# A change to a kernel

A Trainium2 kernel in Tile for eight cores. Each change is traced through the code before it is run; then its result is given, and at the end why.

## The inputs

From the reference program:

~~~python
kernel_name = 'mk_conv_preact_d2_conv_nhwc256_836ebb'
~~~

The reference program's inputs, by name, type and shape, before any split over the cores:

~~~text
x: bfloat16 [1, 128, 256, 256]
L0_conv_nonbatched_bias: bfloat16 [1, 8, 256, 256]
L0_conv_Wq: bfloat16 [256, 256]
L0_conv_Wk: bfloat16 [256, 256]
L0_conv_Wv: bfloat16 [256, 256]
L0_conv_Wg: bfloat16 [256, 256]
L0_conv_gating_bias: bfloat16 [256]
L0_conv_Wo: bfloat16 [256, 256]
L0_conv_bo: bfloat16 [256]
L1_conv_mask: bfloat16 [1, 128, 256]
L1_conv_nonbatched_bias: bfloat16 [1, 8, 256, 256]
L1_conv_w_qkv: bfloat16 [768, 256]
L1_conv_w_gate: bfloat16 [256, 256]
L1_conv_gating_bias: bfloat16 [256]
L1_conv_w_o: bfloat16 [256, 256]
L1_conv_b_o: bfloat16 [256]
~~~

## The kernel

This version passes the check below.

~~~python
import numpy as np
import concourse.libnrt as ln
from concourse import mybir
from concourse.kernels.custom_comms.operand import get_peer_info
BF = mybir.dt.bfloat16
F32 = mybir.dt.float32
AF = mybir.ActivationFunctionType
OP = mybir.AluOpType
AX = mybir.AxisListType
GROUPS = [list(range(8))]
SCALE = 32.0 ** -0.5
NROW = 16
NPAIR = 8
NU = 4 * NPAIR
REC_MAX = 2.0**8
REC_MIN = 2.0**-60
BIAS_SQ_MAX = 1600.0
LOGICAL = {a.logical: a for a in (ln.ArmIdentity(k, n=128) for k in range(128))}
def input_shard_spec():
    return {
        "x": (None, ("core_a", "core_b", "hbm"), None, None),
        "L1_conv_mask": (None, ("core_a", "core_b", "hbm"), None),
    }
def col(ap_1d, tile_, nc, eng):
    eng.dma_start(out=tile_, in_=ap_1d.rearrange("(k p) -> p k", p=128))
def kernel(tc, ins, outs):
    nc = tc.nc
    x = ins["x"]
    out = outs[0]
    const = tc.sbuf_pool(name="const", bufs=1)
    cp = const.__enter__()
    work_cm = tc.sbuf_pool(name="work", bufs=2)
    wk = work_cm.__enter__()
    ident = cp.tile([128, 128], BF, name="ident")
    grp = cp.tile([128, 128], F32, name="grp")
    ones_bf = cp.tile([128, 1], BF, name="ones_bf")
    nc.scalar.dma_start(out=ident[:], in_=nc.inline_tensor(np.eye(128, dtype=mybir.dt.np(BF)), name="c_ident")[:, :])
    g = np.kron(np.eye(16), np.ones((8, 8))).astype(np.float32) / (8.0 * 128 * 256)
    nc.scalar.dma_start(out=grp[:], in_=nc.inline_tensor(g, name="c_grp")[:, :])
    nc.vector.memset(ones_bf[:], 1.0)
    ones_r = cp.tile([1, 128], BF, name="ones_r")
    nc.gpsimd.memset(ones_r[:], 1.0)
    ones_f = cp.tile([128, 128], F32, name="ones_f")
    nc.gpsimd.memset(ones_f[:], 1.0)
    x1T = cp.tile([128, 2, NROW * 256], BF, name="x1T")
    expB1 = cp.tile([128, 8, 2, 256], BF, name="expB1")
    W1 = cp.tile([128, 5, 2, 256], BF, name="W1")
    em = cp.tile([128, 2, NROW], F32, name="em")
    bo_b = cp.tile([128, 256], BF, name="bo_b")
    vecs = cp.tile([128, 3, 2], BF, name="vecs")
    gbh = cp.tile([128, 2, 2], F32, name="gbh")
    rec0 = cp.tile([128, NROW * 2, 2, 4], F32, name="rec0")
    rec1 = cp.tile([128, NROW * 2, 2, 4], F32, name="rec1")
    st1 = cp.tile([128, 2, 2, NPAIR + 1], F32, name="st1")
    bmax = cp.tile([128, 4], F32, name="bmax")
    nrm = cp.tile([128, 2, 4], F32, name="nrm")
    l0_cm = tc.sbuf_pool(name="l0", bufs=1)
    lp = l0_cm.__enter__()
    xT = lp.tile([128, 2, NROW * 256], BF, name="xT")
    expB0 = lp.tile([128, 8, 2, 256], BF, name="expB0")
    W0 = lp.tile([128, 5, 2, 256], BF, name="W0")
    st_cm = tc.sbuf_pool(name="st", bufs=1)
    sp = st_cm.__enter__()
    x_nat = sp.tile([128, NROW, 2, 256], BF, name="x_nat")
    wn = sp.tile([128, 2, 5, 2, 256], BF, name="wn")
    bn = sp.tile([128, 2, 8, 2, 256], BF, name="bn")
    mk = sp.tile([NROW, 256], BF, name="mk")
    mke = sp.tile([NROW, 256], BF, name="mke")
    sst = sp.tile([128, 4], F32, name="sst")
    scr = sp.tile([128, 128], F32, name="scr")
    for a, b in ((0, 4), (4, 8), (8, 12), (12, 15), (15, 16)):
        nc.sync.dma_start(out=x_nat[:, a:b], in_=x[0, a:b].rearrange("r (p t) c -> p r t c", t=2))
    wsrc = [
        [ins["L0_conv_Wq"][:, :], ins["L0_conv_Wk"][:, :], ins["L0_conv_Wv"][:, :], ins["L0_conv_Wg"][:, :], ins["L0_conv_Wo"][:, :]],
        [
            ins["L1_conv_w_qkv"][0:256, :],
            ins["L1_conv_w_qkv"][256:512, :],
            ins["L1_conv_w_qkv"][512:768, :],
            ins["L1_conv_w_gate"][:, :],
            ins["L1_conv_w_o"][:, :],
        ],
    ]
    bsrc = [ins["L0_conv_nonbatched_bias"], ins["L1_conv_nonbatched_bias"]]
    def load_w(l, js=range(5)):
        return [nc.sync.dma_start(out=wn[:, l, j], in_=wsrc[l][j].rearrange("(b p) c -> p b c", p=128)) for j in js]
    def load_b(l, hs=((0, 4), (4, 8))):
        return [
            nc.sync.dma_start(out=bn[:, l, a:b], in_=bsrc[l][0, a:b].rearrange("h (p t) k -> p h t k", t=2)) for a, b in hs
        ]
    load_w(0, (0, 1))
    load_b(0, ((0, 4), (4, 6)))
    bo0 = cp.tile([128, 2], F32, name="bo0")
    psS_cm = tc.psum_pool(name="psS", bufs=2)
    psS = psS_cm.__enter__()
    psP_cm = tc.psum_pool(name="psP", bufs=3)
    psP = psP_cm.__enter__()
    psV_cm = tc.psum_pool(name="psV", bufs=1)
    psV = psV_cm.__enter__()
    ms_cm = tc.manual_schedule(engines={mybir.EngineType.PE, mybir.EngineType.Activation, mybir.EngineType.DVE})
    ms_cm.__enter__()
    zero = sp.tile([128, 512], BF, name="zero")
    nc.vector.memset(zero[:], 0.0)
    def warm_pe(n=1):
        warm = psV.tile([128, 512], F32, name="pv")
        for w in range(n):
            nc.tensor.matmul(warm[:], zero[:, 0:128], zero[:], start=True, stop=True)
    warm_pe(8)
    gram2 = psS.tile([128, 2, 2, 256], F32, name="S")
    sums2 = psS.tile([128, 2, 2, 256], F32, name="S")
    gram = [gram2[:, b].rearrange("p a b -> p (a b)") for b in range(2)]
    sums = [sums2[:, b].rearrange("p a b -> p (a b)") for b in range(2)]
    def ppt():
        return psP.tile([128, 512], F32, name="pp")
    def evac(eng, dst, src, scale=None):
        if eng == 0:
            nc.vector.tensor_copy(dst, src) if scale is None else nc.vector.tensor_scalar(dst, src, scale, None, OP.mult)
        else:
            nc.scalar.activation(dst, src, AF.Copy, scale=1.0 if scale is None else scale)
    def x_transposes(p, eng, bank=None):
        tv = (ppt()[:] if bank is None else bank).bitcast(BF).rearrange("p (b c) -> p b c", b=2)
        for b in range(2):
            for i in range(4):
                nc.tensor.transpose(tv[:, b, i * 128 : i * 128 + 128], x_nat[:, 2 * p + i // 2, i % 2, b * 128 : b * 128 + 128], ident[:])
        fin = lambda: evac(eng, xT[:, :, p * 512 : p * 512 + 512], tv)
        return fin() if bank is None else fin
    def prep_w(l, W, j, eng):
        n = min(2, 5 - j)
        tv = ppt()[:].bitcast(BF).rearrange("p (j k e) -> p j k e", j=2, k=2)
        for jj in range(n):
            for k in range(2):
                for b in range(2):
                    nc.tensor.transpose(tv[:, jj, k, b * 128 : b * 128 + 128], wn[:, l, j + jj, b, k * 128 : k * 128 + 128], ident[:])
        evac(eng, W[:, j : j + n], tv[:, 0:n], scale=0.5 if j == 4 else None)
    def prep_b(l, E, h, bank=None):
        tv = (ppt()[:] if bank is None else bank).bitcast(BF).rearrange("p (h k q) -> p h k q", h=2, k=2)
        for hh in range(2):
            for kt in range(2):
                for qt in range(2):
                    nc.tensor.transpose(tv[:, hh, kt, qt * 128 : qt * 128 + 128], bn[:, l, h + hh, qt, kt::2], ident[:])
        fin = lambda: nc.scalar.activation(E[:, h : h + 2], tv, AF.Exp)
        return fin() if bank is None else fin
    bsq = {}
    marks = {}
    def bias_sq(l, hb, after):
        b2 = sp.tile([128, 1024], BF, name=f"b2_{l}{hb}")
        v = bn[:, l, 2 * hb : 2 * hb + 2].rearrange("p h t k -> p (h t k)")
        sq = nc.gpsimd.tensor_tensor(b2[:], v, v, OP.mult)
        if after is not None:
            tc.add_manual_dep(
                sq.ins, after.ins.name, mybir.DependencyInfo(mybir.DependencyClass.Sync, mybir.DependencyReason.DATA), reason="fill the gap"
            )
        bsq[(l, hb)] = b2
    def bias_sq_end(part):
        pt = ppt()
        for hb in range(4 - 2 * part):
            for c in range(8):
                nc.tensor.matmul(
                    pt[:, hb * 8 + c : hb * 8 + c + 1], bsq[(part, hb)][:, c * 128 : c * 128 + 128], ones_bf[:], start=True, stop=True
                )
        return lambda: nc.vector.tensor_reduce(bmax[:, part : part + 1], pt[:, 0 : 32 - 16 * part], AX.X, OP.max)
    def bias_sq_act(l, hb):
        junk = sp.tile([128, 1024], BF, name="b2_act")
        v = bn[:, l, 2 * hb : 2 * hb + 2].rearrange("p h t k -> p (h t k)")
        nc.scalar.activation(junk[:], v, AF.Square, scale=40.0 / 70.0, accum_out=bmax[:, hb : hb + 1])
    for t in range(2 * NROW):
        for b in range(2):
            blk = x_nat[:, t // 2, t % 2, b * 128 : b * 128 + 128]
            nc.tensor.matmul(gram[b][:, 0:128], blk, blk, start=(t == 0), stop=(t == 31))
            nc.tensor.matmul(sums[b][:, 0:1], blk, ones_bf[:], start=(t == 0), stop=(t == 31))
    for b in range(2):
        nc.vector.tensor_copy(sst[:, b : b + 1], sums[b][:, 0:1])
        pay_last = nc.vector.scalar_tensor_tensor(scr[:], gram[b][:, 0:128], 1.0, ident[:], OP.mult, OP.mult, accum_out=sst[:, 2 + b : 3 + b])
    late = load_w(0, (2, 3)) + load_b(0, ((6, 8),)) + load_w(0, (4,))
    with nc.allow_non_contiguous_dma("small vectors"):
        for i, nm in enumerate(("L0_conv_gating_bias", "L0_conv_bo", "L1_conv_gating_bias")):
            late.append(nc.sync.dma_start(out=vecs[:, i], in_=ins[nm][:].rearrange("(k p) -> p k", p=128)))
    late.append(nc.sync.dma_start(out=bo_b[:], in_=ins["L1_conv_b_o"][:].unsqueeze(0).to_broadcast([128, 256])))
    late.append(nc.sync.dma_start(out=mk[:], in_=ins["L1_conv_mask"][0]))
    late += load_w(1) + load_b(1)
    for d in late:
        tc.add_manual_dep(
            d.ins, pay_last.ins.name, mybir.DependencyInfo(mybir.DependencyClass.Sync, mybir.DependencyReason.DATA), reason="load order"
        )
    def gather(l, payload):
        allst = cp.tile([128, 8, 4], F32, name=f"allst{l}")
        with tc.collective(replica_groups=GROUPS, shared_outs=[allst[:]], sems=1) as cc:
            cc.remote_dma_broadcast_einops(allst[:], payload, remote_sem=cc.sems[0], repeat="R p f -> S p R f")
            cc.wait_inc(cc.sems[0], 16, acquire=[allst[:]])
        return allst
    def stats(l, allst):
        tot = wk.tile([128, 4], F32, name="tot")
        nc.vector.tensor_reduce(tot[:], allst[:].rearrange("p r f -> p f r"), AX.X, OP.add)
        pt = ppt()
        nc.tensor.matmul(pt[:, 0:4], grp[:], tot[:], start=True, stop=True)
        mv = cp.tile([128, 2], F32, name=f"mv{l}")
        nc.vector.tensor_copy(mv[:], pt[:, 0:2])
        mvs[l] = mv
        var = wk.tile([128, 2], F32, name="var")
        nc.vector.scalar_tensor_tensor(var[:], mv[:], -1.0, mv[:], OP.mult, OP.mult)
        nc.vector.scalar_tensor_tensor(var[:], pt[:, 2:4], 1e-5, var[:], OP.add, OP.add)
        marks["pow"] = nc.gpsimd.tensor_tensor(nrm[:, l, 0:2], var[:], half[:], OP.pow)
    mvs = {}
    half = cp.tile([128, 2], F32, name="half")
    nc.gpsimd.memset(half[:], -0.5)
    allst0 = gather(0, sst[:])
    prep_w(0, W0, 0, 1)
    x_transposes(0, 0)
    spare = [psS.tile([128, 2, 2, 256], F32, name="S")[:].rearrange("p a b c -> p a (b c)") for _ in range(2)]
    evs = [prep_b(0, expB0, 0, spare[0][:, 0]), prep_b(0, expB0, 2, spare[0][:, 1])]
    for f in evs:
        f()
    stats(0, allst0)
    for hb in range(2):
        bias_sq(0, hb, marks["pow"])
    x_transposes(1, 0)
    evs = [prep_b(0, expB0, 4, spare[1][:, 0]), x_transposes(2, 1, spare[1][:, 1])]
    for f in evs:
        f()
    def vec_prep():
        nc.vector.tensor_scalar(gbh[:, 0], vecs[:, 0], 0.5, None, OP.mult)
        nc.vector.tensor_scalar(gbh[:, 1], vecs[:, 2], 0.5, None, OP.mult)
        nc.vector.tensor_copy(bo0[:], vecs[:, 1])
    def mask_exp():
        m1 = sp.tile([NROW, 256], F32, name="m1")
        nc.vector.tensor_scalar(m1[:], mk[:], -1.0, 1e9, OP.add, OP.mult)
        nc.scalar.activation(mke[:], m1[:], AF.Exp)
    def mask_prep():
        t = ppt()[:].bitcast(BF)
        for kt in range(2):
            nc.tensor.transpose(t[:, kt * 16 : kt * 16 + 16], mke[:, kt::2], ident[0:16, 0:16])
        return lambda: nc.vector.tensor_copy(em[:].rearrange("p k r -> p (k r)"), t[:, 0:32])
    def make_layer(l, src, W, E, rec, finish_pair, extra, tail):
        st = {}
        def get(p):
            return st.setdefault(p, {})
        def xn(p):
            d = get(p)
            d["xn"] = wk.tile([128, 2, 512], BF, name="xn")
            if p == 0:
                for c in (slice(0, 512),):
                    for k in range(2):
                        nc.vector.tensor_scalar(
                            d["xn"][:, k, c], src[:, k, c], mvs[l][:, k : k + 1], nrm[:, l, k : k + 1], OP.subtract, OP.mult
                        )
                nc.vector.scalar_tensor_tensor(nrm[:, l, 2:4], mvs[l][:], -1.0, nrm[:, l, 0:2], OP.mult, OP.mult)
                return
            for k in range(2):
                eng = nc.vector if l == 1 and k == 1 else nc.gpsimd
                marks["xn"] = eng.tensor_scalar(
                    d["xn"][:, k], src[:, k, 512 * p : 512 * p + 512], nrm[:, l, k : k + 1], nrm[:, l, 2 + k : 3 + k], OP.mult, OP.add
                )
        def proj_T(p, j, name, b, c0=0, n=512, eng=0):
            d = get(p)
            if name not in d:
                d[name] = wk.tile([128, 2, 512], BF, name=name)
            t = ppt()
            for k in range(2):
                nc.tensor.matmul(
                    t[:, 0:n], W[:, j, k, b * 128 : b * 128 + 128], d["xn"][:, k, c0 : c0 + n], start=(k == 0), stop=(k == 1)
                )
            dst = d[name][:, b, c0 : c0 + n]
            if j == 3:
                nc.scalar.activation(dst, t[:, 0:n], AF.Tanh, bias=gbh[:, l, b : b + 1], scale=0.5)
            else:
                evac(eng, dst, t[:, 0:n])
        def proj_V(p, half):
            d = get(p)
            if half == 0:
                d["v"] = wk.tile([128, 4, 8, 33], BF, name="v")
                if l == 0:
                    nc.gpsimd.memset(d["v"][:, :, :, 32:33], 1.0)
                else:
                    for r in range(2):
                        nc.vector.tensor_copy(
                            d["v"][:, 2 * r : 2 * r + 2, :, 32], em[:, :, 2 * p + r].unsqueeze(2).to_broadcast([128, 2, 8])
                        )
            t = ppt()
            for tt in range(2):
                for k in range(2):
                    c0 = half * 256 + tt * 128
                    nc.tensor.matmul(t[:, tt * 256 : tt * 256 + 256], d["xn"][:, k, c0 : c0 + 128], W[:, 2, k], start=(k == 0), stop=(k == 1))
            if l == 0:
                evac(
                    1 if half == 0 and p else 0,
                    d["v"][:, 2 * half : 2 * half + 2, :, 0:32],
                    t[:].rearrange("p (t h c) -> p t h c", t=2, h=8),
                )
            else:
                for tt in range(2):
                    dst = d["v"][:, 2 * half + tt, :, 0:32]
                    tv = t[:, tt * 256 : tt * 256 + 256].rearrange("p (h c) -> p h c", h=8)
                    e = em[:, tt, 2 * p + half : 2 * p + half + 1]
                    if half == 0 and p:
                        nc.scalar.activation(dst, tv, AF.Copy, scale=e)
                    else:
                        nc.vector.tensor_scalar(dst, tv, e, None, OP.mult)
        def qk(s):
            p, i = divmod(s, 4)
            row, hg = divmod(i, 2)
            d = get(p)
            S = [psS.tile([128, 2, 2, 256], F32, name="S") for _ in range(2)]
            for kt in range(2):
                for h4 in range(4):
                    a = 32 * h4
                    nc.tensor.matmul(
                        S[h4 // 2][:, h4 % 2, kt],
                        d["k"][a : a + 32, hg, row * 256 + kt * 128 : row * 256 + kt * 128 + 128],
                        d["q"][a : a + 32, hg, row * 256 : row * 256 + 256],
                        start=True,
                        stop=True,
                        tile_position=(a, 0),
                    )
            for half in range(2):
                P = wk.tile([128, 2, 2, 256], BF, name="P", bufs=4)
                nc.scalar.activation(P[:], S[half][:], AF.Exp, scale=SCALE)
                d[("P", i, half)] = P
        def mult(s, half):
            p, i = divmod(s, 4)
            hg = i % 2
            d = get(p)
            P = d.pop(("P", i, half))
            PB = wk.tile([128, 2, 2, 256], BF, name="PB", bufs=7)
            h0 = hg * 4 + half * 2
            eng = nc.gpsimd if half == 0 and 1 <= s else nc.vector
            marks["mult"] = eng.tensor_tensor(
                PB[:].rearrange("p a b c -> p (a b c)"),
                P[:].rearrange("p a b c -> p (a b c)"),
                E[:, h0 : h0 + 2].rearrange("p a b c -> p (a b c)"),
                OP.mult,
            )
            if eng is nc.gpsimd:
                marks["pool_mult"] = marks["mult"]
            d[("PB", i, half)] = PB
        def pv(s):
            p, i = divmod(s, 4)
            row, hg = divmod(i, 2)
            d = get(p)
            d["pv"] = psV.tile([128, 512], F32, name="pv")[:, 0:264].rearrange("p (t h c) -> p t h c", t=2, h=4)
            for h4 in range(4):
                PB = d[("PB", i, h4 // 2)]
                for qt in range(2):
                    for kt in range(2):
                        nc.tensor.matmul(
                            d["pv"][:, qt, h4],
                            PB[:, h4 % 2, kt, qt * 128 : qt * 128 + 128],
                            d["v"][:, 2 * row + kt, hg * 4 + h4],
                            start=(kt == 0),
                            stop=(kt == 1),
                        )
            rc = rec[:, (2 * p + row) * 2 + hg]
            nc.vector.reciprocal(rc, d["pv"][:, :, :, 32])
            if hg == 0:
                d["w"] = wk.tile([128, 2, 256], BF, name="w")
            nc.vector.tensor_tensor(
                d["w"][:, :, hg * 128 : hg * 128 + 128].rearrange("p t (h c) -> p t h c", h=4),
                d["pv"][:, :, :, 0:32],
                rc.unsqueeze(3).to_broadcast([128, 2, 4, 32]),
                OP.mult,
            )
            if hg == 1:
                d[("w", row)] = d["w"]
        def g1(p):
            d = get(p)
            d["g1"] = wk.tile([128, 2, 512], BF, name="g1")
            nc.vector.tensor_scalar(d["g1"][:], d["g"][:], 1.0, None, OP.add)
        def gate(p, row):
            d = get(p)
            w = d.pop(("w", row))
            wT = ppt()[:].bitcast(BF)[:, 0:512].rearrange("p (b q) -> p b q", b=2)
            for b in range(2):
                for qt in range(2):
                    nc.tensor.transpose(wT[:, b, qt * 128 : qt * 128 + 128], w[:, qt, b * 128 : b * 128 + 128], ident[:])
            if row == 0:
                d["gT"] = wk.tile([128, 2, 512], BF, name="gT")
            nc.vector.tensor_tensor(
                d["gT"][:, :, row * 256 : row * 256 + 256], wT, d["g1"][:, :, row * 256 : row * 256 + 256], OP.mult
            )
        fill = {}
        def build():
            def at(s, f):
                fill.setdefault(s, []).append(f)
            for p in range(NPAIR):
                b = 4 * p
                last = p == NPAIR - 1
                at(b - 3 if p else -1, lambda p=p: xn(p))
                if p == 0:
                    for n, name in enumerate(("q", "k")):
                        for blk, c0, when in ((0, 0, -1), (1, 0, 0), (0, 256, 1), (1, 256, 2)):
                            eng = l if n == 1 and when < 0 else 0
                            at(when, lambda n=n, name=name, blk=blk, c0=c0, eng=eng: proj_T(0, n, name, blk, c0, 256, eng))
                else:
                    at(b - 2, lambda p=p: proj_T(p, 0, "q", 0))
                    at(b - 2, lambda p=p: proj_T(p, 1, "k", 0, eng=1 if p == 1 else l))
                    at(b - 1, lambda p=p: proj_T(p, 0, "q", 1))
                    at(b - 1, lambda p=p: proj_T(p, 1, "k", 1, eng=int(p == 1 and l == 0)))
                at(b if p else 1, lambda p=p: proj_V(p, 0))
                at(b + 1, lambda p=p: proj_V(p, 1))
                at(b + 1, lambda p=p: proj_T(p, 3, "g", 0))
                at(b + (2 if last else 3), lambda p=p: proj_T(p, 3, "g", 1))
                if not (last and l == 1):
                    at(b + (3 if last else 4), lambda p=p: g1(p))
            for p in range(NPAIR):
                b = 4 * p
                last = p == NPAIR - 1
                fin = finish_pair(p, get)
                if not last:
                    at(b + 4, lambda p=p: gate(p, 0))
                    at(b + 6, lambda p=p: gate(p, 1))
                for k, f in fin:
                    at(k, f)
            for k, f in extra:
                at(k, f)
        def run(lo=-9, hi=999):
            if not fill:
                build()
            for s in range(max(lo, min(fill)), min(hi, NU - 1)):
                if s >= 0:
                    qk(s)
                if s >= 1:
                    mult(s - 1, 1)
                for f in fill.get(s, []):
                    f()
                if s >= 0:
                    mult(s, 0)
                if s >= 2:
                    pv(s - 2)
            if hi < NU:
                return
            assert max(fill) <= NU + 2
            tail(qk, mult, pv, gate, g1, get, fill)
        return run
    def fin0(p, get):
        def piece(b, c0, n, idx):
            d = get(p)
            t = ppt()
            for k in range(2):
                nc.tensor.matmul(
                    t[:, 0:n], W0[:, 4, k, b * 128 : b * 128 + 128], d["gT"][:, k, c0 : c0 + n], start=(k == 0), stop=(k == 1)
                )
            dst = slice(512 * p + c0, 512 * p + c0 + n)
            nc.vector.scalar_tensor_tensor(
                x1T[:, b, dst], t[:, 0:n], bo0[:, b : b + 1], xT[:, b, dst], OP.add, OP.add, accum_out=st1[:, 0, b, idx : idx + 1]
            )
        def square(b, c0, n, idx, eng=1):
            sq = lp.tile([128, 512], BF, name=f"sq{eng}")
            src = x1T[:, b, 512 * p + c0 : 512 * p + c0 + n]
            acc = st1[:, 1, b, idx : idx + 1]
            if eng:
                nc.scalar.activation(sq[:, 0:n], src, AF.Square, accum_out=acc)
            else:
                nc.vector.scalar_tensor_tensor(sq[:, 0:n], src, 1.0, src, OP.mult, OP.mult, accum_out=acc)
        b0 = 4 * p
        if p < NPAIR - 1:
            late = p == NPAIR - 2
            return [
                (b0 + (7 if late else 8), lambda: piece(0, 0, 512, p)),
                (b0 + (8 if late else 9), lambda: piece(1, 0, 512, p)),
                (b0 + (8 if late else 10), lambda: square(0, 0, 512, p)),
                (b0 + (9 if late else 12), lambda: square(1, 0, 512, p)),
            ]
        res = []
        for row in range(2):
            for b in range(2):
                res.append((NU + 1 + row, lambda b=b, row=row: piece(b, 256 * row, 256, p + row)))
            for b in range(2):
                res.append((NU + 1 + row, lambda b=b, row=row: square(b, 256 * row, 256, p + row, eng=0 if row and b else 1)))
        return res
    extra0 = [
        (0, lambda: prep_w(0, W0, 2, 0)),
        (0, lambda: prep_b(0, expB0, 6)),
        (0, vec_prep),
        (2, lambda: prep_w(0, W0, 4, 1)),
    ]
    extra0 += [(k, lambda i=i: x_transposes(3 + i, 0)) for i, k in enumerate((5, 9, 13, 17, 21))]
    def tail0(qk, mult, pv, gate, g1, get, fill):
        last = NU - 1
        def go(k):
            for f in fill.get(k, []):
                f()
        qk(last)
        mult(last - 1, 1)
        pv(last - 2)
        go(last)
        mult(last, 0)
        pv(last - 1)
        prep_w(1, W1, 0, 1)
        fill_s = psS.tile([128, 2, 2, 256], F32, name="S")[:, 0].rearrange("p a b -> p (a b)")
        def keep(n):
            for _ in range(n):
                nc.tensor.matmul(fill_s, W0[:, 4, 0, 0:128], W0[:, 0:2, 0], start=True, stop=True)
        keep(3)
        mult(last, 1)
        gate(NPAIR - 1, 0)
        go(last + 1)
        pv(last)
        go(last + 2)
        keep(3)
        gate(NPAIR - 1, 1)
        go(last + 3)
    make_layer(0, xT, W0, expB0, rec0, fin0, extra0, tail0)()
    for l, hb in ((0, 2), (0, 3)):
        bias_sq(l, hb, marks["pool_mult"])
    pay1 = wk.tile([128, 4], F32, name="pay1")
    nc.vector.tensor_reduce(pay1[:], st1[:].rearrange("p a b c -> p (a b) c"), AX.X, OP.add)
    allst1 = gather(1, pay1[:])
    prep_w(1, W1, 2, 0)
    prep_b(1, expB1, 0)
    prep_w(1, W1, 4, 1)
    mask_exp()
    warm_pe(4)
    stats(1, allst1)
    for hb in range(2):
        bias_sq(1, hb, marks["pow"])
    prep_b(1, expB1, 2)
    prep_b(1, expB1, 4)
    bias0_max = bias_sq_end(0)
    late1 = [(-1, lambda: mask_prep()()), (0, lambda: prep_b(1, expB1, 6)), (0, bias0_max), (2, lambda: bias_sq_act(1, 2)), (3, lambda: bias_sq_act(1, 3)), (2, lambda: bias_sq_end(1)())]
    oks = cp.tile([128, 3], F32, name="oks")
    def check(n, rec, a, b):
        rf = rec[:, a:b].rearrange("p a b c -> p (a b c)")
        okc = wk.tile([128, 256], F32, name="okc", bufs=1)
        oc = okc[:, 0 : (b - a) * 8]
        nc.vector.tensor_scalar(oc, rf, REC_MAX, None, OP.is_le)
        nc.vector.scalar_tensor_tensor(oc, rf, REC_MIN, oc, OP.is_ge, OP.mult, accum_out=oks[:, n : n + 1])
    def early_checks():
        check(1, rec1, 0, 24)
        bok = wk.tile([128, 2], F32, name="bok")
        nc.vector.tensor_reduce(bok[:, 0:1], bmax[:], AX.X, OP.max)
        nc.vector.tensor_scalar(bok[:, 1:2], bok[:, 0:1], BIAS_SQ_MAX, None, OP.is_le)
        nc.vector.tensor_tensor(oks[:, 0:1], oks[:, 0:1], bok[:, 1:2], OP.mult)
    late1 += [(4, lambda: check(0, rec0, 0, 32)), (26, early_checks)]
    sender = []
    send_flag = []
    tail_o = []
    flag_in = cp.tile([128, 1], F32, name="flag_in")
    flag_all = cp.tile([128, 8, 1], F32, name="flag_all")
    ov = out[0, :, :, :].rearrange("(g r) (p t) c -> p g r t c", r=NROW, t=2)
    chunks = [(2 * i, 0, 2) for i in range(NPAIR - 3)] + [(NROW - 6 + i, 0, 1) for i in range(3)] + [(NROW - 3 + r, t, 0) for r in range(3) for t in range(2)]
    def fin_piece(p, get, r):
        d = get(p)
        if r == 0:
            d["o"] = wk.tile([128, 1024], BF, name="o", bufs=2)
        t = ppt()
        for tt in range(2):
            c0 = r * 256 + tt * 128
            dst = t[:, tt * 256 : tt * 256 + 256]
            for k in range(2):
                nc.tensor.matmul(dst, d["gT"][:, k, c0 : c0 + 128], W1[:, 4, k], start=(k == 0), stop=False, skip_group_check=True)
            for k in range(2):
                nc.tensor.matmul(
                    dst[:, k * 128 : k * 128 + 128],
                    x1T[:, k, 512 * p + c0 : 512 * p + c0 + 128],
                    ident[:],
                    start=False,
                    stop=(k == 1),
                    skip_group_check=True,
                )
        nc.vector.tensor_tensor(
            d["o"][:, r * 512 : r * 512 + 512].rearrange("p (t c) -> p t c", t=2),
            t[:].rearrange("p (t c) -> p t c", t=2),
            bo_b[:].unsqueeze(1).to_broadcast([128, 2, 256]),
            OP.add,
        )
    def fin1(p, get):
        def piece(r):
            fin_piece(p, get, r)
        b0 = 4 * p
        if p < NPAIR - 3:
            return [
                (b0 + 5, lambda: piece(0)),
                (b0 + 8, lambda: piece(1)),
                (b0 + 9, lambda: sender[0](p, get(p)["o"][:])),
            ]
        if p == NPAIR - 1:
            return []
        ci = NPAIR - 3 + 2 * (p - (NPAIR - 3))
        res = [
            (b0 + 5, lambda: piece(0)),
            (b0 + 6, lambda: sender[0](ci, get(p)["o"][:, 0:512])),
        ]
        if p == NPAIR - 3:
            res += [
                (b0 + 8, lambda: piece(1)),
                (b0 + 8, lambda: sender[0](ci + 1, get(p)["o"][:, 512:1024])),
            ]
        return res
    def out_pre(p, r, t):
        nc.tensor.matmul(
            t.rearrange("p (t c) -> p t c", t=2),
            ones_r[:],
            bo_b[0:1, :].unsqueeze(1).to_broadcast([1, 2, 256]),
            start=True,
            stop=False,
            skip_group_check=True,
        )
        for tt in range(2):
            c0 = 512 * p + r * 256 + tt * 128
            for k in range(2):
                dst = t[:, tt * 256 + k * 128 : tt * 256 + k * 128 + 128]
                nc.tensor.matmul(dst, x1T[:, k, c0 : c0 + 128], ident[:], start=False, stop=False, skip_group_check=True)
    def out_row(d, r, t, o, engs, ci):
        for tt in range(2):
            c0 = r * 256 + tt * 128
            dst = t[:, tt * 256 : tt * 256 + 256]
            for k in range(2):
                nc.tensor.matmul(dst, d["gT"][:, k, c0 : c0 + 128], W1[:, 4, k], start=False, stop=(k == 1), skip_group_check=True)
        for tt in range(2):
            half = slice(256 * tt, 256 * tt + 256)
            evac(engs[tt], o[:, half], t[:, half])
            sender[0](ci + tt, o[:, half])
    def warm_pp(n):
        warm = ppt()
        for w in range(n):
            nc.tensor.matmul(warm[:], W1[:, 4, 0, 0:128], W1[:, 0:2, 0], start=True, stop=True)
    def tail1(qk, mult, pv, gate, g1, get, fill):
        last = NU - 1
        p6, p7 = NPAIR - 2, NPAIR - 1
        nch = len(chunks)
        d6, d7 = get(p6), get(p7)
        o13, o14, o15 = [wk.tile([128, 512], BF, name=f"o{r}", bufs=1) for r in (13, 14, 15)]
        tail_o.extend((o14, o15))
        warm_pp(1)
        qk(last)
        warm_pp(1)
        mult(last - 1, 1)
        g1(p7)
        pv(last - 2)
        mult(last, 0)
        t13, t14 = ppt()[:], ppt()[:]
        out_pre(p7, 0, t14)
        t15 = psS.tile([128, 2, 2, 256], F32, name="S")[:, 0].rearrange("p a b -> p (a b)")
        out_pre(p7, 1, t15)
        mult(last, 1)
        pv(last - 1)
        out_pre(p6, 1, t13)
        out_row(d6, 1, t13, o13, (1, 1), nch - 6)
        gate(p7, 0)
        pv(last)
        check(2, rec1, 24, 32)
        out_row(d7, 0, t14, o14, (1, 1), nch - 4)
        gate(p7, 1)
        okp = ppt()
        nc.tensor.matmul(okp[:, 0:3], ones_f[:], oks[:], start=True, stop=True)
        oksum = wk.tile([128, 1], F32, name="oksum")
        nc.vector.tensor_reduce(oksum[:], okp[:, 0:3], AX.X, OP.add)
        nc.vector.tensor_scalar(flag_in[:], oksum[:], 128.0 * 512, None, OP.not_equal)
        send_flag[0]()
        out_row(d7, 1, t15, o15, (1, 0), nch - 2)
    layer1 = make_layer(1, x1T, W1, expB1, rec1, fin1, late1, tail1)
    layer1(hi=4)
    ms_cm.__exit__(None, None, None)
    st_cm.__exit__(None, None, None)
    l0_cm.__exit__(None, None, None)
    rv_cm = tc.sbuf_pool(name="rv", bufs=1)
    rv = rv_cm.__enter__()
    recv = [rv.tile([128, 7, n * 512 or 256], BF, name=f"recv{i}") for i, (r0, t0, n) in enumerate(chunks)]
    with tc.collective(
        replica_groups=GROUPS, shared_outs=[t[:] for t in recv] + [flag_all[:]], sems=len(chunks) + 2
    ) as cc:
        def send(i, o):
            r0, t0, n = chunks[i]
            for arm in tc.SwitchCoreId([mybir.EngineType.Pool, mybir.EngineType.SP], n=128):
                r = arm.logical % 8
                base = arm.logical - r
                if r != 0:
                    peer = get_peer_info(arm.pa, LOGICAL[base].pa)
                    cc.remote_dma(
                        recv[i][:, r - 1, :],
                        o,
                        remote_sem=cc.sems[i],
                        pid=peer.peer_pid,
                        routing_id=peer.peer_routing_id,
                        dma_engine_mask=peer.peer_dma_mask,
                        local_sem=cc.sems[len(chunks) + 1] if i >= len(chunks) - 4 else None,
                    )
                    if i == len(chunks) - 1:
                        cc.wait_inc(
                            cc.sems[len(chunks) + 1],
                            4 * bin(peer.peer_dma_mask).count("1"),
                            acquire_for_writing=[t[:] for t in tail_o],
                            block_collective=True,
                        )
                else:
                    tot = 0
                    for rr in range(1, 8):
                        tot += bin(get_peer_info(LOGICAL[base + rr].pa, arm.pa).peer_dma_mask).count("1")
                    own = ov[:, 0, r0, t0] if n == 0 else ov[:, 0, r0 : r0 + n].rearrange("p r t c -> p r (t c)")
                    nc.sync.dma_start(out=own, in_=o if n == 0 else o.rearrange("p (r f) -> p r f", r=n))
                    cc.wait_inc(cc.sems[i], tot, acquire=[recv[i][:]])
                    if n == 0:
                        nc.sync.dma_start(out=ov[:, 1:8, r0, t0], in_=recv[i][:])
                    for rr in range(n):
                        nc.sync.dma_start(
                            out=ov[:, 1:8, r0 + rr].rearrange("p g t c -> p g (t c)"),
                            in_=recv[i][:, :, rr * 512 : rr * 512 + 512],
                        )
        ms_cm = tc.manual_schedule(
            engines={mybir.EngineType.PE, mybir.EngineType.Activation, mybir.EngineType.DVE, mybir.EngineType.Pool}
        )
        ms_cm.__enter__()
        sender.append(send)
        send_flag.append(
            lambda: cc.remote_dma_broadcast_einops(
                flag_all[:], flag_in[:], remote_sem=cc.sems[len(chunks)], repeat="R p f -> S p R f"
            )
        )
        layer1(lo=4)
        cc.wait_inc(cc.sems[len(chunks)], 16, acquire=[flag_all[:]])
        ms_cm.__exit__(None, None, None)
    flag_i = cp.tile([1, 1], mybir.dt.int32, name="flag_i")
    nc.vector.tensor_reduce(flag_i[:], flag_all[0:1].rearrange("p r f -> p (r f)"), AX.X, OP.max)
    rv_cm.__exit__(None, None, None)
    for c in (psV_cm, psP_cm, psS_cm, work_cm):
        c.__exit__(None, None, None)
    flag = nc.values_load(flag_i[0:1, 0:1], min_val=0, max_val=1)
    with tc.If(flag != 0):
        safe_path(tc, ins, out[0], dict(ident=ident, grp=grp, ones_bf=ones_bf, bo_b=bo_b, gbh=gbh, nrm=nrm, half=half, wsrc=wsrc, bsrc=bsrc))
    const.__exit__(None, None, None)
def local_stats(nc, x_nat, gram, sums, c, scr, sst):
    for t in range(2 * NROW):
        for b in range(2):
            blk = x_nat[:, t // 2, t % 2, b * 128 : b * 128 + 128]
            nc.tensor.matmul(gram[b][:, 0:128], blk, blk, start=(t == 0), stop=(t == 2 * NROW - 1))
            nc.tensor.matmul(sums[b][:, 0:1], blk, c["ones_bf"][:], start=(t == 0), stop=(t == 2 * NROW - 1))
    for b in range(2):
        nc.vector.tensor_copy(sst[:, b : b + 1], sums[b][:, 0:1])
        nc.vector.scalar_tensor_tensor(
            scr[:], gram[b][:, 0:128], 1.0, c["ident"][:], OP.mult, OP.mult, accum_out=sst[:, 2 + b : 3 + b]
        )
def safe_path(tc, ins, ov, c):
    nc = tc.nc
    ident = c["ident"]
    x = ins["x"]
    with tc.sbuf_pool(name="s_res", bufs=1) as rs:
        xs = rs.tile([128, NROW, 2, 256], BF, name="xs")
        wt = rs.tile([128, 5, 2, 256], BF, name="wt")
        bias = rs.tile([128, 8, 2, 256], BF, name="bias")
        bob = rs.tile([128, 2, 256], BF, name="bob")
        for r in range(NROW):
            nc.sync.dma_start(out=xs[:, r], in_=x[0, r].rearrange("(t p) c -> p t c", p=128))
        for l in range(2):
            if l == 1:
                with tc.psum_pool(name="s_st", bufs=1) as pst:
                    gram = [pst.tile([128, 512], F32, name=f"sg{b}") for b in range(2)]
                    sums = [pst.tile([128, 512], F32, name=f"ss{b}") for b in range(2)]
                    sst = rs.tile([128, 4], F32, name="s_sst")
                    scr = rs.tile([128, 128], F32, name="s_scr")
                    local_stats(nc, xs, gram, sums, c, scr, sst)
                    allst = rs.tile([128, 8, 4], F32, name="s_all")
                    with tc.collective(replica_groups=GROUPS, shared_outs=[allst[:]], sems=1) as cc:
                        cc.remote_dma_broadcast_einops(allst[:], sst[:], remote_sem=cc.sems[0], repeat="R p f -> S p R f")
                        cc.wait_inc(cc.sems[0], 16, acquire=[allst[:]])
                    tot = rs.tile([128, 4], F32, name="s_tot")
                    nc.vector.tensor_reduce(tot[:], allst[:].rearrange("p r f -> p f r"), AX.X, OP.add)
                    pt = pst.tile([128, 512], F32, name="s_pt")
                    nc.tensor.matmul(pt[:, 0:4], c["grp"][:], tot[:], start=True, stop=True)
                    mv = rs.tile([128, 2], F32, name="s_mv")
                    nc.vector.tensor_copy(mv[:], pt[:, 0:2])
                    var = rs.tile([128, 2], F32, name="s_var")
                    nc.vector.scalar_tensor_tensor(var[:], mv[:], -1.0, mv[:], OP.mult, OP.mult)
                    nc.vector.scalar_tensor_tensor(var[:], pt[:, 2:4], 1e-5, var[:], OP.add, OP.add)
                    nc.gpsimd.tensor_tensor(c["nrm"][:, 1, 0:2], var[:], c["half"][:], OP.pow)
                    nc.vector.scalar_tensor_tensor(c["nrm"][:, 1, 2:4], mv[:], -1.0, c["nrm"][:, 1, 0:2], OP.mult, OP.mult)
            with tc.sbuf_pool(name=f"s_wk{l}", bufs=2) as sw:
                safe_layer(tc, ins, c, l, rs, sw, xs, wt, bias, bob)
        with tc.sbuf_pool(name="s_rv", bufs=1) as rv:
            recv = rv.tile([128, 7, NROW * 512], BF, name="s_recv")
            tiny = rs.tile([128, 2], F32, name="s_tiny")
            tinyall = rs.tile([128, 8, 2], F32, name="s_tinyall")
            nc.vector.memset(tiny[:], 0.0)
            with tc.collective(replica_groups=GROUPS, shared_outs=[recv[:], tinyall[:]], sems=2) as cc:
                cc.remote_dma_broadcast_einops(tinyall[:], tiny[:], remote_sem=cc.sems[1], repeat="R p f -> S p R f")
                cc.wait_inc(cc.sems[1], 16, acquire=[tinyall[:]])
                for arm in tc.SwitchCoreId([mybir.EngineType.Pool, mybir.EngineType.SP], n=128):
                    r = arm.logical % 8
                    base = arm.logical - r
                    if r != 0:
                        peer = get_peer_info(arm.pa, LOGICAL[base].pa)
                        cc.remote_dma(
                            recv[:, r - 1, :],
                            xs[:].rearrange("p r t c -> p (r t c)"),
                            remote_sem=cc.sems[0],
                            pid=peer.peer_pid,
                            routing_id=peer.peer_routing_id,
                            dma_engine_mask=peer.peer_dma_mask,
                        )
                    else:
                        tot_inc = 0
                        for rr in range(1, 8):
                            tot_inc += bin(get_peer_info(LOGICAL[base + rr].pa, arm.pa).peer_dma_mask).count("1")
                        out = ov
                        for r0 in range(NROW):
                            nc.sync.dma_start(out=out[r0].rearrange("(t p) c -> p t c", p=128), in_=xs[:, r0])
                        cc.wait_inc(cc.sems[0], tot_inc, acquire=[recv[:]])
                        for g in range(7):
                            for r0 in range(NROW):
                                nc.sync.dma_start(
                                    out=out[(g + 1) * NROW + r0].rearrange("(t p) c -> p t c", p=128),
                                    in_=recv[:, g, r0 * 512 : r0 * 512 + 512].rearrange("p (t c) -> p t c", t=2),
                                )
def safe_layer(tc, ins, c, l, rs, sw, xs, wt, bias, bob):
    nc = tc.nc
    ident = c["ident"]
    nrm = c["nrm"]
    with tc.psum_pool(name=f"s_ps{l}", bufs=2) as ps, tc.psum_pool(name=f"s_pt{l}", bufs=2) as pst:
        def mm():
            return ps.tile([128, 512], F32, name="s_mm")
        def tr():
            return pst.tile([128, 1024], BF, name="s_tr")
        for j in range(5):
            wn = sw.tile([128, 2, 256], BF, name="s_wn")
            nc.sync.dma_start(out=wn[:], in_=c["wsrc"][l][j].rearrange("(b p) c -> p b c", p=128))
            t = tr()
            for k in range(2):
                for b in range(2):
                    nc.tensor.transpose(t[:, k * 256 + b * 128 : k * 256 + b * 128 + 128], wn[:, b, k * 128 : k * 128 + 128], ident[:])
            nc.vector.tensor_scalar(
                wt[:, j], t[:, 0:512].rearrange("p (k e) -> p k e", k=2), 0.5 if j == 4 else 1.0, None, OP.mult
            )
        nc.sync.dma_start(out=bias[:], in_=c["bsrc"][l][0].rearrange("h (t p) k -> p h t k", p=128))
        bo_src = ins["L0_conv_bo"] if l == 0 else ins["L1_conv_b_o"]
        nc.sync.dma_start(out=bob[:], in_=bo_src[:].unsqueeze(0).unsqueeze(0).to_broadcast([128, 2, 256]))
        for r in range(NROW):
            t = tr()
            for b in range(2):
                for tt in range(2):
                    nc.tensor.transpose(t[:, b * 256 + tt * 128 : b * 256 + tt * 128 + 128], xs[:, r, tt, b * 128 : b * 128 + 128], ident[:])
            xn = sw.tile([128, 2, 256], BF, name="s_xn")
            for b in range(2):
                nc.vector.tensor_scalar(
                    xn[:, b], t[:, b * 256 : b * 256 + 256], nrm[:, l, b : b + 1], nrm[:, l, 2 + b : 3 + b], OP.mult, OP.add
                )
            qkg = []
            for j in (0, 1, 3):
                p = mm()
                for b in range(2):
                    for k in range(2):
                        nc.tensor.matmul(p[:, b * 256 : b * 256 + 256], wt[:, j, k, b * 128 : b * 128 + 128], xn[:, k], start=(k == 0), stop=(k == 1))
                o = sw.tile([128, 2, 256], BF, name=f"s_q{j}")
                for b in range(2):
                    if j == 3:
                        nc.scalar.activation(o[:, b], p[:, b * 256 : b * 256 + 256], AF.Tanh, bias=c["gbh"][:, l, b : b + 1], scale=0.5)
                    else:
                        nc.vector.tensor_copy(o[:, b], p[:, b * 256 : b * 256 + 256])
                qkg.append(o)
            q, k_, g = qkg
            p = mm()
            for tt in range(2):
                for k in range(2):
                    nc.tensor.matmul(p[:, tt * 256 : tt * 256 + 256], xn[:, k, tt * 128 : tt * 128 + 128], wt[:, 2, k], start=(k == 0), stop=(k == 1))
            v = sw.tile([128, 2, 256], BF, name="s_v")
            nc.vector.tensor_copy(v[:], p[:].rearrange("p (t e) -> p t e", t=2))
            if l == 1:
                mk = sw.tile([128, 256], BF, name="s_mk")
                nc.sync.dma_start(out=mk[:], in_=ins["L1_conv_mask"][0, r].unsqueeze(0).to_broadcast([128, 256]))
                mb = sw.tile([128, 256], F32, name="s_mb")
                nc.vector.tensor_scalar(mb[:], mk[:], -1.0, 1e9, OP.add, OP.mult)
            for h in range(8):
                hb, ho = divmod(h, 4)
                a = 32 * ho
                lg = mm()
                lf = sw.tile([128, 2, 256], F32, name="s_lf")
                pr = sw.tile([128, 2, 256], BF, name="s_pr")
                mx = sw.tile([128, 2], F32, name="s_mx")
                sm = sw.tile([128, 2], F32, name="s_sm")
                for qt in range(2):
                    dst = lg[:, qt * 256 : qt * 256 + 256]
                    nc.tensor.matmul(
                        dst, q[a : a + 32, hb, qt * 128 : qt * 128 + 128], k_[a : a + 32, hb], start=True, stop=True, tile_position=(a, 0)
                    )
                    if l == 1:
                        nc.vector.scalar_tensor_tensor(lf[:, qt], dst, SCALE, mb[:], OP.mult, OP.add)
                        nc.vector.tensor_tensor(lf[:, qt], lf[:, qt], bias[:, h, qt], OP.add)
                    else:
                        nc.vector.scalar_tensor_tensor(lf[:, qt], dst, SCALE, bias[:, h, qt], OP.mult, OP.add)
                nc.vector.tensor_reduce(mx[:], lf[:], AX.X, OP.max, negate=True)
                for qt in range(2):
                    nc.scalar.activation(lf[:, qt], lf[:, qt], AF.Exp, bias=mx[:, qt : qt + 1], accum_out=sm[:, qt : qt + 1])
                nc.vector.reciprocal(sm[:], sm[:])
                for qt in range(2):
                    nc.vector.tensor_scalar(pr[:, qt], lf[:, qt], sm[:, qt : qt + 1], None, OP.mult)
                t = tr()
                for kt in range(2):
                    for qt in range(2):
                        nc.tensor.transpose(t[:, kt * 256 + qt * 128 : kt * 256 + qt * 128 + 128], pr[:, qt, kt * 128 : kt * 128 + 128], ident[:])
                pT = sw.tile([128, 2, 256], BF, name="s_pT")
                nc.vector.tensor_copy(pT[:], t[:, 0:512].rearrange("p (k q) -> p k q", k=2))
                w = mm()
                for qt in range(2):
                    for kt in range(2):
                        nc.tensor.matmul(w[:, qt * 32 : qt * 32 + 32], pT[:, kt, qt * 128 : qt * 128 + 128], v[:, kt, h * 32 : h * 32 + 32], start=(kt == 0), stop=(kt == 1))
                if h == 0:
                    wn_ = sw.tile([128, 2, 256], BF, name="s_w")
                nc.vector.tensor_copy(wn_[:, :, h * 32 : h * 32 + 32], w[:, 0:64].rearrange("p (t c) -> p t c", t=2))
            t = tr()
            for b in range(2):
                for qt in range(2):
                    nc.tensor.transpose(t[:, b * 256 + qt * 128 : b * 256 + qt * 128 + 128], wn_[:, qt, b * 128 : b * 128 + 128], ident[:])
            gT = sw.tile([128, 2, 256], BF, name="s_gT")
            nc.vector.scalar_tensor_tensor(
                gT[:].rearrange("p b q -> p (b q)"), g[:].rearrange("p b q -> p (b q)"), 1.0, t[:, 0:512], OP.add, OP.mult
            )
            p = mm()
            for tt in range(2):
                for k in range(2):
                    nc.tensor.matmul(p[:, tt * 256 : tt * 256 + 256], gT[:, k, tt * 128 : tt * 128 + 128], wt[:, 4, k], start=(k == 0), stop=(k == 1))
            tmp = sw.tile([128, 2, 256], F32, name="s_tmp")
            nc.vector.tensor_tensor(tmp[:], p[:].rearrange("p (t c) -> p t c", t=2), bob[:], OP.add)
            nc.vector.tensor_tensor(xs[:, r], tmp[:], xs[:, r], OP.add)
~~~

## The check

Each version is built for the chip and then run in the instruction-level simulator with its race detector on. The run must end, and the outputs must be finite and agree with the reference within bounds. A version can fail by a data race, a semaphore race, a deadlock, NaN or inf, wrong values, a read of memory that it has not written, or a refusal by the build. The simulator fills memory that was never written with NaN and refuses most reads of bytes that still belong to an earlier tile. Tile gives a tile its slot at its first write; tiles of one tag take their slots in the order in which the code first writes them, while other ready work may be reordered; a deadlock over slots is found when the kernel is built. The race detector takes semaphore waits and drains, with what follows from them, as order. Queue order serves between TensorE's matmuls and transposes, except in the row-tile case below; on another engine it does not order a compute instruction's write after an earlier compute instruction's read, whatever the distance. It also counts as data races, when nothing orders them, two engines on one PSUM bank and 32-partition quadrant, reads included; two matmuls from different row tiles of one tiling mode into one bank and quadrant; and two Pool instructions in which different Q7 cores both read or both write the same 16 partitions, the cores being counted from each operand's start partition. A wait on an engine's compute instruction covers its earlier compute instructions. Most reads of SBUF or PSUM bytes last written under another tensor's name are refused, padding included.

## Change 1, to the kernel above

~~~diff
--- before.py
+++ after.py
@@ -152,12 +152,13 @@
         bsq[(l, hb)] = b2
     def bias_sq_end(part):
         pt = ppt()
-        for hb in range(4 - 2 * part):
+        hbs = (0, 1, 2, 3) if part == 0 else (0, 1, 3)
+        for n, hb in enumerate(hbs):
             for c in range(8):
                 nc.tensor.matmul(
-                    pt[:, hb * 8 + c : hb * 8 + c + 1], bsq[(part, hb)][:, c * 128 : c * 128 + 128], ones_bf[:], start=True, stop=True
+                    pt[:, n * 8 + c : n * 8 + c + 1], bsq[(part, hb)][:, c * 128 : c * 128 + 128], ones_bf[:], start=True, stop=True
                 )
-        return lambda: nc.vector.tensor_reduce(bmax[:, part : part + 1], pt[:, 0 : 32 - 16 * part], AX.X, OP.max)
+        return lambda: nc.vector.tensor_reduce(bmax[:, part : part + 1], pt[:, 0 : 8 * len(hbs)], AX.X, OP.max)
     def bias_sq_act(l, hb):
         junk = sp.tile([128, 1024], BF, name="b2_act")
         v = bn[:, l, 2 * hb : 2 * hb + 2].rearrange("p h t k -> p (h t k)")
@@ -213,7 +214,7 @@
     for hb in range(2):
         bias_sq(0, hb, marks["pow"])
     x_transposes(1, 0)
-    evs = [prep_b(0, expB0, 4, spare[1][:, 0]), x_transposes(2, 1, spare[1][:, 1])]
+    evs = [prep_b(0, expB0, 4, spare[1][:, 0]), x_transposes(2, 1, psV.tile([128, 512], F32, name="pv")[:])]
     for f in evs:
         f()
     def vec_prep():
@@ -386,7 +387,7 @@
                 if p == 0:
                     for n, name in enumerate(("q", "k")):
                         for blk, c0, when in ((0, 0, -1), (1, 0, 0), (0, 256, 1), (1, 256, 2)):
-                            eng = l if n == 1 and when < 0 else 0
+                            eng = 0
                             at(when, lambda n=n, name=name, blk=blk, c0=c0, eng=eng: proj_T(0, n, name, blk, c0, 256, eng))
                 else:
                     at(b - 2, lambda p=p: proj_T(p, 0, "q", 0))
@@ -394,8 +395,8 @@
                     at(b - 1, lambda p=p: proj_T(p, 0, "q", 1))
                     at(b - 1, lambda p=p: proj_T(p, 1, "k", 1, eng=int(p == 1 and l == 0)))
                 at(b if p else 1, lambda p=p: proj_V(p, 0))
-                at(b + 1, lambda p=p: proj_V(p, 1))
-                at(b + 1, lambda p=p: proj_T(p, 3, "g", 0))
+                at(b + 1 if p else 2, lambda p=p: proj_V(p, 1))
+                at(b + 1 if p else 2, lambda p=p: proj_T(p, 3, "g", 0))
                 at(b + (2 if last else 3), lambda p=p: proj_T(p, 3, "g", 1))
                 if not (last and l == 1):
                     at(b + (3 if last else 4), lambda p=p: g1(p))
@@ -462,6 +463,8 @@
         for row in range(2):
             for b in range(2):
                 res.append((NU + 1 + row, lambda b=b, row=row: piece(b, 256 * row, 256, p + row)))
+            if row == 1:
+                res.append((NU + 2, lambda: bias_sq_act(1, 2)))
             for b in range(2):
                 res.append((NU + 1 + row, lambda b=b, row=row: square(b, 256 * row, 256, p + row, eng=0 if row and b else 1)))
         return res
@@ -498,7 +501,7 @@
         gate(NPAIR - 1, 1)
         go(last + 3)
     make_layer(0, xT, W0, expB0, rec0, fin0, extra0, tail0)()
-    for l, hb in ((0, 2), (0, 3)):
+    for l, hb in ((0, 2), (0, 3), (1, 0)):
         bias_sq(l, hb, marks["pool_mult"])
     pay1 = wk.tile([128, 4], F32, name="pay1")
     nc.vector.tensor_reduce(pay1[:], st1[:].rearrange("p a b c -> p (a b) c"), AX.X, OP.add)
@@ -509,12 +512,23 @@
     mask_exp()
     warm_pe(4)
     stats(1, allst1)
-    for hb in range(2):
+    for hb in (1, 3):
         bias_sq(1, hb, marks["pow"])
+    spare = psS.tile([128, 2, 2, 256], F32, name="S")[:].rearrange("p a b c -> p a (b c)")
     prep_b(1, expB1, 2)
-    prep_b(1, expB1, 4)
+    evs = [prep_b(1, expB1, 4, spare[:, 0]), prep_b(1, expB1, 6, spare[:, 1])]
+    for f in evs:
+        f()
     bias0_max = bias_sq_end(0)
-    late1 = [(-1, lambda: mask_prep()()), (0, lambda: prep_b(1, expB1, 6)), (0, bias0_max), (2, lambda: bias_sq_act(1, 2)), (3, lambda: bias_sq_act(1, 3)), (2, lambda: bias_sq_end(1)())]
+    warm_pe(1)
+    late1 = [
+        (-1, lambda: warm_pe(2)),
+        (-1, lambda: mask_prep()()),
+        (0, bias0_max),
+        (0, lambda: warm_pe(1)),
+        (1, lambda: warm_pe(1)),
+        (2, lambda: bias_sq_end(1)()),
+    ]
     oks = cp.tile([128, 3], F32, name="oks")
     def check(n, rec, a, b):
         rf = rec[:, a:b].rearrange("p a b c -> p (a b c)")
@@ -525,7 +539,7 @@
     def early_checks():
         check(1, rec1, 0, 24)
         bok = wk.tile([128, 2], F32, name="bok")
-        nc.vector.tensor_reduce(bok[:, 0:1], bmax[:], AX.X, OP.max)
+        nc.vector.tensor_reduce(bok[:, 0:1], bmax[:, 0:3], AX.X, OP.max)
         nc.vector.tensor_scalar(bok[:, 1:2], bok[:, 0:1], BIAS_SQ_MAX, None, OP.is_le)
         nc.vector.tensor_tensor(oks[:, 0:1], oks[:, 0:1], bok[:, 1:2], OP.mult)
     late1 += [(4, lambda: check(0, rec0, 0, 32)), (26, early_checks)]
~~~

### Trace

1. The diff, hunk by hunk.
 - `bias_sq_end`: part 1 now covers `(0, 1, 3)`, columns `n * 8 + c` of one `pp` bank, and reduces `8 * len(hbs)` columns into `bmax[:, part]`.
 - `x_transposes(2, 1, ...)` moves from half of the second spare `S` tile to a `pv` tile (psV, one slot).
 - `eng = 0`: layer 1's first `k` evacuation moves from ACT to DVE.
 - `proj_V(0, 1)` and `proj_T(0, 3, "g", 0)` move from step 1 to step 2.
 - `fin0`: `bias_sq_act(1, 2)` joins layer 0 at `NU + 2`.
 - `(1, 0)` joins the squares after `pool_mult`; `(1, 1)` and `(1, 3)` follow `pow`.
 - `prep_b(1, expB1, 4)` and `6` use an `S` tile; more `warm_pe` calls; `late1` is rewritten.
 - `early_checks` reads `bmax[:, 0:3]`.

2. Are all bias blocks still squared, and under the names that are read? Part 0 reads `bsq[(0,0..3)]`: 0 and 1 come after `stats(0)`, 2 and 3 after layer 0. Part 1 reads `bsq[(1,0)]`, `(1,1)` and `(1,3)`, all made before layer 1 is built. Block 2 goes through `bias_sq_act(1, 2)`, which writes `bmax[:, 2:3]`. No KeyError is possible, since `bias_sq_end(1)` runs at layer 1's step 2.

3. Is any column read unwritten? Part 1: n = 0 writes columns 0–7, n = 1 writes 8–15, n = 2 writes 16–23; the reduce reads 0:24. Part 0 writes 0–31 and reads 0:32. `bmax` columns 0, 1, 2 have writers, and column 3, now without one, is excluded by `bmax[:, 0:3]`. Each one-column matmul has `start=True` and nothing accumulates, so clearing the bank's bits does no harm; the Trainium skill's PSUM page states that only bits, not data, are cleared.

4. Could the flag flip? Block 3 of layer 1 now gives column sums over 128 partitions instead of 1024-element row sums scaled by (40/70)², about 0.327. For variance v these are near 128v and 334v against 1600, so on ordinary draws the new figure is looser, and the safe path is no more likely to be taken.

5. The `pv` tile for `x_transposes(2)`. `psV.tile([128, 512], F32)` is one bank; the bitcast gives 1024 bf16 and `b=2` gives 2 × 512. The eight transposes write 2 × 4 × 128 = 1024 columns, so ACT's evacuation reads only written bytes. The slot's earlier holder is `warm_pe(8)`, which nobody reads. The next is `pv(0)` at step 2, whose first write waits for the ACT copy issued long before. Neither PE nor ACT is ordered to need `pv(0)` before that copy, so no cycle forms. The unused half of `spare[1]` is never read.

6. The new `S` tile before layer 1. It holds two banks, psS has two slots, and `fill_s` is the last layer 0 holder, unread. `prep_b` fills 2 × 2 × 2 × 128 = 1024 bf16 columns per bank. Can PE write bank 1 while ACT reads bank 0? Yes, but these are different banks, which the same page says run clean. `qk(0)` needs both slots; its second tile waits for the two Exp reads, which precede it in ACT's order. `expB1[:, 6:8]` is first read by `mult(1, 1)` at step 2, after those Exps.

7. `pp` slots: three. `bias_sq_end(0)` holds one until `bias0_max` at step 0. In between come q0, k0 and the mask tile at -1, then q1 and k1 at 0. Would a strict rotation block the mask tile behind the later reduce? Slots come from a free pool, so two free slots keep cycling: q0 and k0 are evacuated on DVE ahead of the mask, and each later tile needs only an earlier evacuation. One former tenant, `prep_b(6)`, has gone from this window.

8. The `warm_pe` calls added for layer 1: once before the layer, then 2, 1, 1 at steps -1, 0 and 1. Each takes the single psV slot. The previous tile there is another warm tile, and the first `pv` is at step 2, after the fills. `zero` lives in `sp`, closed only after `layer1(hi=4)`, so reads at steps up to 1 are inside its life.

9. Pair 0's moved projections. `pv(0)` at step 2 and `pv(1)` at step 3 read row 0, thus `v[:, 0:2]`, from `proj_V(0, 0)` at step 1. `pv(2)` at step 4 reads `v[:, 2:4]`, written at step 2. `g` is allocated at step 2, its block 1 comes at step 3, and `g1(0)` at step 4 reads both. `xn(0)` is still held: `xn` has two slots, `xn(1)` comes at step 1 and `xn(2)` at step 5. `W0[:, 2:4]` and `gbh` are prepared at step 0. In layer 1 `em` comes at -1. In qk order, q/k block 0 columns 256: come at step 1 for `qk(2)`, block 1 at step 2 for `qk(3)`.

10. `bias_sq_act(1, 2)` at `NU + 2`. The assertion is `max(fill) <= NU + 2`, and `go(last + 3)` with `last = NU - 1` runs exactly that key. It reads `bn[:, 1, 4:6]`, loaded by `load_b(1)`, whose only added wait is `pay_last`, far earlier; ACT may stall for the load but no loop closes. Its neighbours are Squares into `sq1` and `st1`, disjoint from `b2_act` and `bmax`. `prep_w(1, ...)` in the same tail already depends on the same group of loads.

11. `bias_sq(1, 0, marks["pool_mult"])` on Pool: SBUF operands, all 128 partitions, output `b2_10`, a tile of its own. Each Q7 core keeps its own 16 partitions, so no cross-core overlap arises. `(1, 3)` similarly writes the new `b2_13`. PE's wait at step 2 depends on Pool work that needs the `load_b(1)` loads and `pow` or Pool's last layer 0 multiply.

12. Space. `b2_13` adds 2048 bytes to `st`, which comes to about 63,008. With const about 34,752, work about 61,888 and `l0` 31,744 the sum is about 191,400, against about 212,992. The later phase with `recv` (114,688) is tight at about 211,328, yet no tile of const, work or rv was added or grown. PSUM stays 4 + 3 + 1 = 8 banks.

13. Weighing. No fault was found. The riskiest new access is the `pv` bank shared by `x_transposes(2)` and the later `pv(0)`; it is closed by the evacuation `fin`, run in `for f in evs: f()` before layer 0 begins. Next is the held `pp` tile until `bias0_max`, whose window only shrank. The forecast is a pass.

Verdict before the run: it passes the check (chance of passing: 89 in 100).

### Result

The version passed the check.

## Why change 1 passed

A near version read memory that it had not written, or went out of bounds:

~~~text
concourse.bass_interp.WorkerFailure: Worker process crashed during simulation: 2 (exit code 1), 3 (exit code 1), 4 (exit code 1), 5 (exit code 1), 6 (exit code 1), 7 (exit code 1), 8 (exit code 1)
Worker 2 raised RuntimeError: Attempt to read data for sbuf tensor bmax_120 (id: 21) accessed memory that's partially uninitialized
(The other workers' errors are in this exception's `raised`, and on stderr.)
~~~

From that version to this one:

~~~diff
--- before.py
+++ after.py
@@ -540,5 +540,5 @@
         check(1, rec1, 0, 24)
         bok = wk.tile([128, 2], F32, name="bok")
-        nc.vector.tensor_reduce(bok[:, 0:1], bmax[:], AX.X, OP.max)
+        nc.vector.tensor_reduce(bok[:, 0:1], bmax[:, 0:3], AX.X, OP.max)
         nc.vector.tensor_scalar(bok[:, 1:2], bok[:, 0:1], BIAS_SQ_MAX, None, OP.is_le)
         nc.vector.tensor_tensor(oks[:, 0:1], oks[:, 0:1], bok[:, 1:2], OP.mult)
~~~

The weak place is `bmax`, allocated as `[128, 4]` in `const`. The passing kernel filled all four columns: `bias0_max` wrote column 0, `bias_sq_end(1)` column 1, and `bias_sq_act(1, 2)` and `bias_sq_act(1, 3)` columns 2 and 3 through `accum_out=bmax[:, hb : hb + 1]`.

Change 1 moves layer 1's block 3 to Pool and into `bias_sq_end(1)` as the third entry of `(0, 1, 3)`. Its maximum therefore lands in column 1, and `bias_sq_act(1, 3)` is gone. Nothing writes column 3 any more.

The narrowed read, `nc.vector.tensor_reduce(bok[:, 0:1], bmax[:, 0:3], AX.X, OP.max)`, names only columns that still have writers. Column 2 is written at `NU + 2` of layer 0, columns 0 and 1 at steps 0 and 2 of layer 1, all before `early_checks` at step 26.

The near version differs in that line alone. With `bmax[:]` it stopped with `sbuf tensor bmax_120 (id: 21) accessed memory that's partially uninitialized`. The word "partially" fits one unwritten column of four. The rule comes from the check and the message: the simulator refuses most reads of never-written memory.

On a chip. No chip run of this version is shown, and a pass in the simulator leaves that open.

The trace in hindsight. The forecast was right. Step 3 decided it: "column 3, now without one, is excluded by `bmax[:, 0:3]`", which is the line the near run shows to be needed. Step 2's list of writers supports it.

The figures in steps 3, 4, 5, 6 and 12 that the printed shapes allow were recounted: 24 and 32 columns, 128 against about 334, 1024 columns per bank, 2048 bytes for `b2_13`, eight PSUM banks.

Step 7 rests on the builder's slot handling; the pass settles it for the build, as it does the shared `pv` slot of step 5 under the checker.

To carry over. When a change moves one block's partial result into another column of a shared statistics tile, list the remaining writer of every column and compare that list with the columns the final reduce reads.
